# A change to a kernel

A Trainium2 kernel in Tile for eight cores. Each change is traced through the code before it is run; then its result is given, and at the end why.

## The inputs

From the reference program:

~~~python
kernel_name = 'mk_vit_tower_d1_tok_img2048_r4_af148f'
~~~

The reference program's inputs, by name, type and shape, before any split over the cores:

~~~text
x: bfloat16 [8, 256, 64, 2]
L0_tok_log_dt: bfloat16 [256]
L0_tok_log_w_real: bfloat16 [256, 64]
L0_tok_w_imag: bfloat16 [256, 64]
L0_attn_w_q: bfloat16 [512, 2048]
L0_attn_w_k: bfloat16 [512, 512]
L0_attn_w_v: bfloat16 [512, 512]
L0_attn_w_o: bfloat16 [2048, 512]
L0_ffn_select_weight: bfloat16 [8, 512, 8]
L0_ffn_select_mean_diff: bfloat16 [8, 512]
L0_ffn_imp_center: bfloat16 [8]
L0_ffn_imp_slope: bfloat16 [8]
L0_ffn_lora_update: bfloat16 [8, 512, 8]
L0_ffn_lora_degen: bfloat16 [8, 512, 8]
L0_ffn_bias_w: bfloat16 [8, 512]
L0_ffn_debias_w: bfloat16 [8, 512]
~~~

## The kernel

This version passes the check below.

~~~python
import numpy as np
import ml_dtypes
import concourse.bass as bass
import concourse.tile as tile
from concourse import mybir
from concourse.libnrt import PhysicalAddress, get_dma_mask_from_physical, logical_to_physical_core_id
BF = mybir.dt.bfloat16
F32 = mybir.dt.float32
ACT = mybir.ActivationFunctionType
ALU = mybir.AluOpType
AX = mybir.AxisListType
ET = mybir.EngineType
MAGIC = 12582912.0
TWO_PI = 6.283185
def input_shard_spec():
    ax = ("core_a", "core_b", "hbm")
    return {
        "x": (None, ax, None, None),
        "L0_tok_log_dt": (ax,),
        "L0_tok_log_w_real": (ax, None),
        "L0_tok_w_imag": (ax, None),
    }
def bc(ap, axis, n):
    ap = ap.unsqueeze(axis)
    shape = list(ap.shape)
    shape[axis] = n
    return ap.broadcast_to(shape)
def host_consts():
    p = np.arange(128)
    ident = np.eye(128, dtype=np.float32)
    mask = np.where(p[None, :] > p[:, None], np.float32(-1e30), np.float32(0.0))
    mask = np.concatenate([np.zeros((128, 128), np.float32), mask], axis=1)
    ones = np.ones((128, 128), np.float32)
    d = p % 64
    inv = 1.0 / 10000.0 ** (np.arange(0, 128, 2, dtype=np.float64) / 128)
    ang = np.arange(256)[None, :] * inv[d][:, None]
    cos, sin = np.cos(ang), np.sin(ang)
    sgn = np.where(p < 64, 1.0, -1.0)[:, None]
    sc = 1.0 / np.sqrt(128.0)
    sin_s = sin * sgn
    blob = np.concatenate([ident, ones, mask, cos * sc, sin_s * sc, cos, sin], axis=1)
    r = p % 2
    ph = np.zeros((128, 6), np.float64)
    ph[:, 0] = np.where(r == 0, 0.25, 0.0)
    ph[:, 1] = np.where(r == 0, 0.5, 0.25)
    ph[:, 2] = 0.25
    ph[:, 3] = 0.0
    ph[:, 4] = np.where(r == 0, 0.25, 0.5)
    ph[:, 5] = np.where(r == 0, 0.5, -0.25)
    lvec = np.concatenate([np.arange(16) * 8.0, np.arange(8), np.arange(4) * 128.0])
    f = np.zeros((128, 64), np.float64)
    f[:, 0:28] = lvec[None, :]
    f[:, 28:34] = ph
    f[:, 34:40] = ph * TWO_PI
    f[:, 40] = 1e-5
    f[:, 41] = np.float64(TWO_PI) * 0.25
    f[:, 42:50] = 8.0 - np.arange(8)[None, :]
    perm = np.zeros((128, 128), np.float32)
    perm[p ^ 1, p] = np.where(r == 0, -1.0, 1.0)
    blob = np.concatenate([ident, perm, blob[:, 128:]], axis=1)
    return blob.astype(ml_dtypes.bfloat16), f.astype(np.float32)
def kernel(tc, ins, outs):
    nc = tc.nc
    out = outs[0]
    V, S, G, T, SY = nc.vector, nc.scalar, nc.gpsimd, nc.tensor, nc.sync
    x, log_dt, lwr, wim = ins["x"], ins["L0_tok_log_dt"], ins["L0_tok_log_w_real"], ins["L0_tok_w_imag"]
    wq, wk, wv, wo = (ins["L0_attn_w_" + c] for c in "qkvo")
    fsel, fmean, fcen, fslo, fupd, fdeg, fbias, fdeb = (
        ins["L0_ffn_" + n] for n in ("select_weight", "select_mean_diff", "imp_center", "imp_slope",
                                     "lora_update", "lora_degen", "bias_w", "debias_w"))
    cb_np, cf_np = host_consts()
    cb_d = nc.inline_tensor(cb_np)
    cf_d = nc.inline_tensor(cf_np)
    groups = [list(range(8))]
    with (
        tc.sbuf_pool(name="w", bufs=1) as wp,
        tc.sbuf_pool(name="wk", bufs=2) as kp,
        tc.sbuf_pool(name="xs", bufs=6) as xp_,
        tc.psum_pool(name="mm", bufs=2) as pm,
        tc.psum_pool(name="sc", bufs=2) as psc,
        tc.psum_pool(name="pt", bufs=2) as ppt,
        tc.psum_pool(name="po", bufs=1) as ppo,
        tc.psum_pool(name="acc", bufs=1) as pac,
    ):
        S.preload_act_table_set("natural_log_exp_and_others")
        ldt = wp.tile([32, 1], BF, name="ldt")
        wrw = wp.tile([32, 64], BF, name="wrw")
        wiw = wp.tile([32, 64], BF, name="wiw")
        xt = wp.tile([128, 2, 128], BF, name="xt")
        cf = wp.tile([128, 64], F32, name="cf")
        cb0 = wp.tile([128, 384], BF, name="cb0")
        cb = wp.tile([128, 1280], BF, name="cb")
        SY.dma_start(out=ldt[:], in_=log_dt[:].unsqueeze(1))
        SY.dma_start(out=wrw[:], in_=lwr[:, :])
        SY.dma_start(out=wiw[:], in_=wim[:, :])
        SY.dma_start(out=cf[:], in_=cf_d[:, :])
        SY.dma_start(out=xt[:], in_=x[:, :, :, :].flatten().rearrange("(t p f) -> p t f", t=2, p=128))
        SY.dma_start(out=cb0[:], in_=cb_d[:, 0:384])
        ident, perm, ones = (cb0[:, 128 * i:128 * i + 128] for i in range(3))
        maskb = cb[:, 0:256]
        cosk, sink, cosq, sinq = (cb[:, 256 + 256 * i:512 + 256 * i] for i in range(4))
        eps = cf[:, 40:41]
        wk_s = wp.tile([128, 4, 512], BF, name="wk_s")
        wv_s = wp.tile([128, 4, 512], BF, name="wv_s")
        wq_s = wp.tile([128, 4, 2048], BF, name="wq_s")
        wo_s = wp.tile([128, 16, 512], BF, name="wo_s")
        SY.dma_start(out=wk_s[:], in_=wk.rearrange("(b p) d -> p b d", p=128))
        SY.dma_start(out=cb[:], in_=cb_d[:, 384:1664])
        SY.dma_start(out=wv_s[:], in_=wv.rearrange("(b p) d -> p b d", p=128))
        for i in range(4):
            SY.dma_start(out=wq_s[:, i, :], in_=wq[128 * i:128 * i + 128, :])
        order = tc.manual_schedule(engines={ET.PE, ET.DVE, ET.Activation, ET.Pool})
        order.__enter__()
        w1cm = tc.sbuf_pool(name="w1", bufs=1)
        w1 = w1cm.__enter__()
        identf = w1.tile([32, 32], F32, name="identf")
        G.memset(identf[:], 0.0)
        G.affine_select(out=identf[:], in_=identf[:], pattern=[[-1, 32]], compare_op=ALU.not_equal, fill=1.0,
                        base=0, channel_multiplier=1)
        dt_ = w1.tile([32, 1], F32, name="dt_")
        en = w1.tile([32, 64], F32, name="en")
        S.activation(out=dt_[:], in_=ldt[:], func=ACT.Exp)
        S.activation(out=en[:], in_=wrw[:], func=ACT.Exp)
        nat = w1.tile([32, 4, 64, 2], F32, name="nat")
        w2 = w1.tile([32, 64], F32, name="w2")
        w3 = w1.tile([32, 64], F32, name="w3")
        V.tensor_scalar(nat[:, 1], bc(en[:], 2, 2), dt_[:], -1.0, ALU.mult, ALU.mult)
        V.tensor_scalar(nat[:, 0], bc(wiw[:], 2, 2), dt_[:], 1.0 / (2.0 * np.pi), ALU.mult, ALU.mult)
        G.tensor_tensor(w2[:], en[:], en[:], ALU.mult)
        G.tensor_tensor(w3[:], wiw[:], wiw[:], ALU.mult)
        G.tensor_tensor(w2[:], w2[:], w3[:], ALU.add)
        tps = [(pm, "mm"), (pm, "mm"), (psc, "s"), (psc, "s")]
        tq = w1.tile([128, 4, 32], F32, name="tq")
        def nat_t(i, eng):
            pool_, tag_ = tps[i]
            tp = pool_.tile([128, 32], F32, name=f"tp{i}", tag=tag_)
            T.transpose(tp[:], nat[:, i].rearrange("h n r -> h (n r)"), identf[:])
            if eng is S:
                S.copy(tq[:, i, :], tp[:])
            else:
                eng.tensor_copy(tq[:, i, :], tp[:])
        nat_t(1, V)
        nat_t(0, V)
        lvec = cf[:, 0:28]
        tt = w1.tile([128, 28, 32], F32, name="tt")
        ee = w1.tile([128, 28, 32], BF, name="ee")
        aa = w1.tile([128, 28, 32], F32, name="aa")
        er_t = w1.tile([128, 32], F32, name="er_t")
        er = er_t[:]
        kk = w1.tile([128, 2, 28, 32], F32, name="kk")
        dd = w1.tile([128, 2, 28, 32], F32, name="dd")
        ss = w1.tile([128, 2, 28, 32], BF, name="ss")
        tab = w1.tile([128, 2, 28, 32], BF, name="tab")
        rng = [(0, 16), (0, 16), (16, 24), (16, 24), (24, 28), (24, 28)]
        def scaled(dst, i, lo, hi, eng):
            eng.tensor_tensor(dst[:, lo:hi, :], bc(tq[:, i, :], 1, hi - lo), bc(lvec[:, lo:hi], 2, 32), ALU.mult)
        def trig(*gs):
            for g in gs:
                lo, hi = rng[g]
                V.tensor_scalar(kk[:, g % 2, lo:hi, :], tt[:, lo:hi, :], cf[:, 28 + g:29 + g], MAGIC, ALU.add, ALU.add)
            for g in gs:
                lo, hi = rng[g]
                V.scalar_tensor_tensor(dd[:, g % 2, lo:hi, :], kk[:, g % 2, lo:hi, :], MAGIC, tt[:, lo:hi, :],
                                       ALU.subtract, ALU.subtract)
        def sin(g):
            lo, hi = rng[g]
            return S.activation(out=ss[:, g % 2, lo:hi, :], in_=dd[:, g % 2, lo:hi, :], func=ACT.Sin,
                                scale=-TWO_PI, bias=cf[:, 34 + g:35 + g])
        scaled(tt, 0, 0, 16, V)
        scaled(aa, 1, 16, 28, G)
        scaled(aa, 1, 0, 16, V)
        scaled(tt, 0, 16, 28, G)
        S.activation(out=er, in_=tq[:, 1, :], func=ACT.Exp)
        S.activation(out=w3[:], in_=w2[:], func=ACT.Ln)
        S.activation(out=w2[:], in_=w3[:], func=ACT.Exp, scale=-1.0)
        S.activation(out=ee[:, 16:28, :], in_=aa[:, 16:28, :], func=ACT.Exp)
        S.activation(out=ee[:, 0:16, :], in_=aa[:, 0:16, :], func=ACT.Exp)
        G.tensor_tensor(nat[:, 2], bc(en[:], 2, 2), bc(w2[:], 2, 2), ALU.mult)
        G.tensor_tensor(nat[:, 3], bc(wiw[:], 2, 2), bc(w2[:], 2, 2), ALU.mult)
        trig(0)
        trig(2, 3)
        trig(4, 5)
        sin(0)
        sin(2)
        z1 = w1.tile([128, 6, 32], F32, name="z1")
        S.activation(out=z1[:, 0, :], in_=dd[:, 0, 17, :], func=ACT.Sin, scale=-TWO_PI, bias=cf[:, 36:37])
        sin(3)
        S.activation(out=z1[:, 1, :], in_=dd[:, 1, 17, :], func=ACT.Sin, scale=-TWO_PI)
        nat_t(2, S)
        nat_t(3, S)
        xps = [ppt.tile([128, 256], BF, name=f"xps{i}", tag="pt") for i in range(2)]
        xdup = w1.tile([128, 2, 2, 64, 2], BF, name="xdup")
        xd = w1.tile([128, 2, 256], BF, name="xd")
        xv = xt[:].rearrange("p t (n r) -> p t n r", r=2)
        for comp in range(2):
            G.tensor_copy(xdup[:, comp], bc(xv[:, :, :, comp], 3, 2))
            for ti in range(2):
                T.transpose(xps[comp][:, 128 * ti:128 * ti + 128],
                            xdup[:, comp, ti].rearrange("p n r -> p (n r)"), ident)
        V.tensor_tensor(tab[:, 0, 0:16, :], ss[:, 0, 0:16, :], ee[:, 0:16, :], ALU.mult)
        xvp = ppo.tile([128, 16, 32], F32, name="xvp", tag="po")
        T.matmul(xvp[:], perm, tab[:, 0, 0:16, :], start=True, stop=True)
        V.tensor_tensor(tab[:, :, 16:24, :], ss[:, :, 16:24, :], bc(ee[:, 16:24, :], 1, 2), ALU.mult)
        sin(4)
        sin(5)
        S.copy(tab[:, 1, 0:16, :], xvp[:])
        for comp in range(2):
            S.copy(xd[:, comp, :], xps[comp][:])
        S.preload_act_table_set("natural_log_exp_and_others")
        NQ = 4
        HQ = 32 // NQ
        zab = [[w1.tile([128, 16, 8, HQ], BF, name=f"z{v}{hh}") for hh in range(NQ)] for v in range(2)]
        def zprod(v, hh):
            hs = slice(HQ * hh, HQ * hh + HQ)
            (G if hh == NQ - 1 else V).tensor_tensor(zab[v][hh][:], bc(tab[:, v, 0:16, hs], 2, 8), bc(tab[:, v, 16:24, hs], 1, 16), ALU.mult)
        zprod(0, NQ - 1)
        zprod(1, NQ - 1)
        V.tensor_tensor(z1[:, 3, :], z1[:, 0, :], er, ALU.mult)
        V.scalar_tensor_tensor(z1[:, 4, :], z1[:, 1, :], 2.0, er, ALU.mult, ALU.mult)
        V.tensor_scalar(z1[:, 3, :], z1[:, 3, :], -1.0, 2.0, ALU.add, ALU.mult)
        zprod(0, 0)
        fr = w1.tile([128, 4, 32], F32, name="fr")
        V.tensor_tensor(fr[:, 0:2, :], bc(z1[:, 3, :], 1, 2), tq[:, 2:4, :], ALU.mult)
        V.tensor_tensor(fr[:, 2:4, :], bc(z1[:, 4, :], 1, 2), tq[:, 2:4, :], ALU.mult)
        V.tensor_tensor(tab[:, :, 24:28, :], ss[:, :, 24:28, :], bc(ee[:, 24:28, :], 1, 2), ALU.mult)
        fq = w1.tile([128, 2, 32], BF, name="fq")
        V.tensor_tensor(fq[:, 0, :], fr[:, 3, :], fr[:, 0, :], ALU.subtract)
        V.scalar_tensor_tensor(fq[:, 1, :], fr[:, 2, :], -1.0, fr[:, 1, :], ALU.mult, ALU.subtract)
        zprod(1, 0)
        g1 = w1.tile([128, 2, 4, 32], BF, name="g1")
        g2 = w1.tile([128, 2, 4, 32], BF, name="g2")
        gg = w1.tile([128, 2, 4, 32], BF, name="gg")
        V.tensor_tensor(g1[:], tab[:, :, 24:28, :], bc(bc(fq[:, 0, :], 1, 4), 1, 2), ALU.mult)
        V.tensor_tensor(g2[:], tab[:, :, 24:28, :], bc(bc(fq[:, 1, :], 1, 4), 1, 2), ALU.mult)
        V.tensor_tensor(gg[:, 0], g1[:, 0], g2[:, 1], ALU.add)
        V.tensor_tensor(gg[:, 1], g1[:, 1], g2[:, 0], ALU.subtract)
        r1 = w1.tile([128, 8, 4, 32], BF, name="r1")
        r2 = w1.tile([128, 8, 4, 32], BF, name="r2")
        xdv = xd[:].rearrange("p k (c h) -> p k c h", c=8)
        V.tensor_tensor(r1[:], bc(xdv[:, 0], 2, 4), bc(gg[:, 0], 1, 8), ALU.mult)
        V.tensor_tensor(r2[:], bc(xdv[:, 1], 2, 4), bc(gg[:, 1], 1, 8), ALU.mult)
        V.tensor_tensor(r1[:], r1[:], r2[:], ALU.add)
        send = wp.tile([128, 8, 4, 32], BF, name="send")
        for hh in range(NQ):
            if 0 < hh < NQ - 1:
                zprod(0, hh)
                zprod(1, hh)
            pool_, tag_ = tps[hh]
            ps = pool_.tile([128, HQ, 32], F32, name=f"s1_{hh}", tag=tag_)
            for h in range(HQ):
                rhs = r1[:, :, :, HQ * hh + h].rearrange("p c b -> p (c b)")
                for v in range(2):
                    T.matmul(ps[:, h, :], zab[v][hh][:, :, :, h].rearrange("p i j -> p (i j)"), rhs,
                             start=(v == 0), stop=(v == 1))
            S.copy(send[:, :, :, HQ * hh:HQ * hh + HQ], ps[:].rearrange("p h (c b) -> p c b h", c=8))
        order.__exit__(None, None, None)
        w1cm.__exit__(None, None, None)
        xr = wp.tile([128, 8, 128], BF, name="xr")
        with tc.collective(replica_groups=groups, shared_outs=[xr[:]], sems=1) as cc:
            (recv,) = cc.sems
            inc = cc.remote_dma_broadcast_einops(xr[:], send[:].rearrange("p c b h -> p c (b h)"),
                                                 remote_sem=recv, rearrange="R p S f -> S p R f")
            cc.wait_inc(recv, inc, acquire=[xr[:]])
        xrv = xr[:].rearrange("p r (b h) -> p r b h", b=4)
        xrb = xr[:].rearrange("p r (b h) -> p b r h", b=4)
        xm = wp.tile([128, 4, 256], BF, name="xm")
        sq = wp.tile([128, 4, 256], BF, name="sq")
        xc = wp.tile([128, 4, 256], BF, name="xc")
        s1 = psc.tile([128, 256], F32, name="ln_s1", tag="s")
        for b in range(4):
            T.matmul(s1[:], ones, xrv[:, :, b, :], start=(b == 0), stop=(b == 3))
        first = None
        for b in range(4):
            i_ = V.scalar_tensor_tensor(xm[:, b, :].rearrange("p (r h) -> p r h", r=8),
                                        s1[:].rearrange("p (r h) -> p r h", r=8), -1.0 / 512, xrb[:, b],
                                        ALU.mult, ALU.add)
            first = first or i_
            S.activation(out=sq[:, b, :], in_=xm[:, b, :], func=ACT.Square)
        G.tensor_copy(xc[:].rearrange("p b (r h) -> p b r h", r=8), xrb)
        def after_a2a(ins_):
            tc.add_manual_dep(ins_.ins, first.ins.name, mybir.DependencyInfo(
                mybir.DependencyClass.Sync, mybir.DependencyReason.DATA), reason="load behind the exchange")
        for i in range(4):
            after_a2a(SY.dma_start(out=wo_s[:, 4 * i:4 * i + 4, :],
                                   in_=wo[512 * i:512 * i + 512, :].rearrange("(b p) d -> p b d", p=128)))
        wf = wp.tile([128, 4, 144], BF, name="wf")
        dg = wp.tile([128, 4, 8, 9], BF, name="dg")
        md = wp.tile([24, 512], BF, name="md")
        rhs72 = wp.tile([72, 512], BF, name="rhs72")
        cs = wp.tile([1, 16], BF, name="cs")
        G.memset(wf[:, :, 64:136], 0.0)
        wfs = wf[:, :, 0:64].rearrange("p b (n s) -> p b n s", n=8)
        wfu = wf[:, :, 64:136].rearrange("p b (n s) -> p b n s", n=8)
        with nc.allow_non_contiguous_dma("ffn weights"):
            for b in range(4):
                sl = slice(128 * b, 128 * b + 128)
                after_a2a(SY.dma_start(out=wfs[:, b], in_=fsel[:, sl, :].rearrange("n p s -> p n s")))
                after_a2a(SY.dma_start(out=wfu[:, b, :, 0:8], in_=fupd[:, sl, :].rearrange("n p s -> p n s")))
                after_a2a(SY.dma_start(out=dg[:, b, :, 0:8], in_=fdeg[:, sl, :].rearrange("n p s -> p n s")))
        after_a2a(SY.dma_start(out=md[0:8, :], in_=fmean[:, :]))
        after_a2a(SY.dma_start(out=md[8:16, :], in_=fdeb[:, :]))
        after_a2a(SY.dma_start(out=md[16:24, :], in_=fbias[:, :]))
        after_a2a(SY.dma_start(out=cs[:, 0:8], in_=fcen[:].unsqueeze(0)))
        after_a2a(SY.dma_start(out=cs[:, 8:16], in_=fslo[:].unsqueeze(0)))
        lpcm = tc.sbuf_pool(name="late", bufs=1)
        lp = lpcm.__enter__()
        kT = lp.tile([128, 4, 256], BF, name="kT")
        kR = lp.tile([128, 4, 256], BF, name="kR")
        qA = [lp.tile([128, 2, 256], BF, name=f"qA{i}") for i in range(8)]
        qB = [lp.tile([128, 2, 256], BF, name=f"qB{i}") for i in range(8)]
        v_s = [lp.tile([128, 512], BF, name=f"v{i}") for i in range(2)]
        def proj_mm(w, col0):
            ps = pm.tile([128, 2, 256], F32, name="pj", tag="mm")
            for j in range(2):
                for b in range(4):
                    T.matmul(ps[:, j, :], w[:, b, col0 + 128 * j:col0 + 128 * j + 128], xm[:, b, :],
                             start=(b == 0), stop=(b == 3))
            xs = xp_.tile([128, 2, 256], BF, name="rp_x")
            S.copy(xs[:], ps[:])
            return xs
        def rope(xs, dst, cosT, sinT, add_eng):
            ta = kp.tile([128, 2, 256], BF, name="rp_a")
            tb = kp.tile([128, 2, 256], BF, name="rp_b")
            V.tensor_tensor(tb[0:64], xs[64:128], bc(sinT[64:128], 1, 2), ALU.mult)
            V.tensor_tensor(tb[64:128], xs[0:64], bc(sinT[0:64], 1, 2), ALU.mult)
            V.tensor_tensor(ta[:], xs[:], bc(cosT, 1, 2), ALU.mult)
            add_eng.tensor_tensor(dst, ta[:], tb[:], ALU.add)
        xk = [proj_mm(wk_s, 0)]
        s2 = psc.tile([128, 256], F32, name="ln_s2", tag="s")
        for b in range(4):
            T.matmul(s2[:], ones, sq[:, b, :], start=(b == 0), stop=(b == 3))
        s2t = ppo.tile([128, 2], F32, name="ln_s2t", tag="po")
        for i in range(2):
            for b in range(4):
                T.matmul(s2t[:, i:i + 1], sq[:, b, 128 * i:128 * i + 128], ones[:, 0:1], start=(b == 0), stop=(b == 3))
        rs = wp.tile([128, 256], BF, name="rs")
        lnv1 = wp.tile([128, 258], F32, name="lnv1")
        rt = wp.tile([128, 2], F32, name="rt")
        S.activation(out=lnv1[:, 0:256], in_=s2[:], func=ACT.Ln, bias=eps, scale=1.0 / 512)
        S.activation(out=rs[:], in_=lnv1[:, 0:256], func=ACT.Exp, scale=-0.5)
        tbl = wp.tile([128, 4, 256], BF, name="tbl")
        V.tensor_tensor(tbl[:, 0:2], cb[:, 256:768].rearrange("p (k t) -> p k t", k=2), bc(rs[:], 1, 2), ALU.mult)
        xk.append(proj_mm(wk_s, 256))
        S.activation(out=lnv1[:, 256:258], in_=s2t[:], func=ACT.Ln, bias=eps, scale=1.0 / 512)
        S.activation(out=rt[:], in_=lnv1[:, 256:258], func=ACT.Exp, scale=-0.5)
        xq = {}
        def q_proj(g):
            xq[g] = [proj_mm(wq_s, 512 * g + 256 * i) for i in range(2)]
        def q_rope(g, eng):
            for i in range(2):
                V.tensor_tensor(qA[2 * g + i][:], xq[g][i][:], bc(tbl[:, 2], 1, 2), ALU.mult)
                eng.tensor_tensor(qB[2 * g + i][:], xq[g][i][:], bc(tbl[:, 3], 1, 2), ALU.mult)
        def k_rope(i):
            ks = slice(2 * i, 2 * i + 2)
            rope(xk[i], kT[:, ks, :], tbl[:, 0], tbl[:, 1], V)
            V.tensor_copy(kR[0:64, ks, :], kT[64:128, ks, :])
            V.tensor_scalar(kR[64:128, ks, :], kT[0:64, ks, :], -1.0, None, ALU.mult)
        def v_proj():
            for i in range(2):
                ps = pm.tile([128, 512], F32, name="pv", tag="mm")
                for b in range(4):
                    T.matmul(ps[:], xm[:, b, 128 * i:128 * i + 128], wv_s[:, b, :], start=(b == 0), stop=(b == 3))
                S.activation(out=v_s[i][:], in_=ps[:], func=ACT.Copy, scale=rt[:, i:i + 1])
        def q_half(g, i):
            xq.setdefault(g, []).append(proj_mm(wq_s, 512 * g + 256 * i))
        k_rope(0)
        V.tensor_tensor(tbl[:, 2:4], cb[:, 768:1280].rearrange("p (k t) -> p k t", k=2), bc(rs[:], 1, 2), ALU.mult)
        q_proj(0)
        q_rope(0, V)
        q_proj(1)
        k_rope(1)
        q_rope(1, G)
        q_half(2, 0)
        oT = lp.tile([128, 16, 256], BF, name="oT")
        fin = []
        mt = wp.tile([128, 4, 24], BF, name="mt")
        pr = wp.tile([128, 4, 144], BF, name="pr")
        csb = wp.tile([128, 24], F32, name="csb")
        kc = wp.tile([128, 144], F32, name="kc")
        wm = wp.tile([128, 144], F32, name="wm")
        wc = wp.tile([128, 4, 144], BF, name="wc")
        def prep_a():
            mps = ppt.tile([128, 4, 24], BF, name="mps", tag="pt")
            for b in range(4):
                T.transpose(mps[:, b, :], md[:, 128 * b:128 * b + 128], ident[0:24, 0:24])
            V.tensor_scalar(mt[:], mps[:], -1.0, None, ALU.mult)
            G.tensor_scalar(dg[:, :, :, 8], mt[:, :, 16:24], -1.0, None, ALU.mult)
            G.tensor_scalar(wf[:, :, 136:144], mt[:, :, 0:8], 2.0, None, ALU.mult)
            prs = pr[:, :, 0:64].rearrange("p b (n s) -> p b n s", n=8)
            pru = pr[:, :, 64:136].rearrange("p b (n s) -> p b n s", n=8)
            for b in range(4):
                G.tensor_tensor(prs[:, b], wfs[:, b], bc(mt[:, b, 0:8], 2, 8), ALU.mult)
                G.tensor_tensor(pru[:, b], wfu[:, b], bc(mt[:, b, 8:16], 2, 9), ALU.mult)
            G.tensor_tensor(pr[:, :, 136:144], mt[:, :, 0:8], mt[:, :, 0:8], ALU.mult)
        def prep_b():
            dps = ppt.tile([72, 512], BF, name="dps", tag="pt")
            for b in range(4):
                T.transpose(dps[:, 128 * b:128 * b + 128], dg[:, b].rearrange("p n s -> p (n s)"), ident)
            V.tensor_copy(rhs72[:], dps[:])
            cps = ppo.tile([128, 16], F32, name="cps", tag="po")
            T.matmul(cps[:], ones[0:1, :], cs[:], start=True, stop=True)
            V.tensor_copy(csb[:, 0:16], cps[:])
            G.tensor_tensor(csb[:, 16:24], csb[:, 0:8], csb[:, 8:16], ALU.mult)
            G.tensor_scalar(csb[:, 8:16], csb[:, 8:16], -1.0, None, ALU.mult)
        def prep_c():
            kps = ppo.tile([128, 2, 144], F32, name="kps", tag="po")
            for b in range(4):
                T.matmul(kps[:, 0], ones, pr[:, b, :], start=(b == 0), stop=(b == 3))
            for b in range(4):
                T.matmul(kps[:, 1], ones, wf[:, b, :], start=(b == 0), stop=(b == 3))
            V.tensor_copy(kc[:], kps[:, 0])
            V.tensor_scalar(wm[:], kps[:, 1], 1.0 / 512, None, ALU.mult)
            V.memset(kc[:, 64:136].rearrange("p (n s) -> p n s", n=8)[:, :, 8], 1.0)
            G.tensor_tensor(wc[:], wf[:], bc(wm[:], 1, 4), ALU.subtract)
        def ffn_a(t_, h2):
            d = {}
            hb = kp.tile([128, 512], BF, name="hb")
            S.copy(hb[:], h2[:])
            st = kp.tile([128, 6], F32, name="st")
            mv = kp.tile([128, 2], F32, name="mv")
            V.bn_stats(st[:], h2[:])
            V.bn_aggr(mv[:], st[:])
            if t_ == 0:
                hf = kp.tile([128, 512], F32, name="hf")
                S.copy(hf[:], h2[:])
            else:
                hf = h2
            lnv = kp.tile([128, 4], F32, name="lnv")
            rstd = lnv[:, 1:2]
            S.activation(out=lnv[:, 0:1], in_=mv[:, 1:2], func=ACT.Ln, bias=eps)
            S.activation(out=rstd, in_=lnv[:, 0:1], func=ACT.Exp, scale=-0.5)
            xp = ppt.tile([128, 512], BF, name="xp", tag="pt")
            for b in range(4):
                T.transpose(xp[:, 128 * b:128 * b + 128], hb[:, 128 * b:128 * b + 128], ident)
            hT = kp.tile([128, 512], BF, name="hT")
            V.tensor_copy(hT[:], xp[:])
            n0 = lnv[:, 2:3]
            G.tensor_tensor(lnv[:, 3:4], mv[:, 1:2], rstd, ALU.mult)
            G.tensor_tensor(n0, lnv[:, 3:4], rstd, ALU.mult)
            G.tensor_scalar(n0, n0, 512.0, None, ALU.mult)
            return hT, hf, mv, rstd, n0
        def ffn_b(t_, hT, hf, mv, rstd, n0):
            fp = ppo.tile([128, 144], F32, name="fp", tag="po")
            for b in range(4):
                T.matmul(fp[:], hT[:, 128 * b:128 * b + 128], wc[:, b, :], start=(b == 0), stop=(b == 3))
            fs = kp.tile([128, 144], F32, name="fs")
            V.scalar_tensor_tensor(fs[:], fp[:], rstd, kc[:], ALU.mult, ALU.add)
            sm = kp.tile([128, 8, 8], F32, name="sm")
            V.tensor_scalar(sm[:, 1, :], fs[:, 136:144], n0, None, ALU.add)
            a2 = kp.tile([128, 8, 8], F32, name="a2")
            fsv = fs[:, 0:64].rearrange("p (n s) -> p n s", n=8)
            V.tensor_tensor(a2[:], fsv, fsv, ALU.mult)
            V.reciprocal(sm[:, 1, :], sm[:, 1, :])
            V.tensor_reduce(sm[:, 0, :], a2[:], AX.X, ALU.add)
            V.tensor_tensor(sm[:, 1, :], sm[:, 1, :], csb[:, 8:16], ALU.mult)
            V.tensor_tensor(sm[:, 0, :], sm[:, 0, :], sm[:, 1, :], ALU.mult)
            V.tensor_tensor(sm[:, 0, :], sm[:, 0, :], csb[:, 16:24], ALU.add)
            S.activation(out=sm[:, 2, :], in_=sm[:, 0, :], func=ACT.Exp)
            return hf, mv, rstd, fs, sm
        def ffn_c(t_, hf, mv, rstd, fs, sm):
            V.tensor_scalar(sm[:, 2, :], sm[:, 2, :], 1e38, 1.0, ALU.min, ALU.add)
            V.reciprocal(sm[:, 2, :], sm[:, 2, :])
            gm = kp.tile([128, 6], F32, name="gm")
            V.tensor_reduce(gm[:, 0:1], sm[:, 2, :], AX.X, ALU.max)
            G.tensor_scalar(gm[:, 2:3], gm[:, 0:1], -1.0, 1.0, ALU.mult, ALU.add)
            G.tensor_tensor(gm[:, 3:4], gm[:, 2:3], rstd, ALU.mult)
            G.tensor_scalar(gm[:, 4:5], gm[:, 3:4], 1.0, None, ALU.add)
            G.tensor_tensor(gm[:, 5:6], gm[:, 3:4], mv[:, 0:1], ALU.mult)
            G.tensor_scalar(gm[:, 5:6], gm[:, 5:6], -1.0, None, ALU.mult)
            hx = kp.tile([128, 512], F32, name="hx")
            S.activation(out=hx[:], in_=hf[:], func=ACT.Identity, scale=gm[:, 4:5], bias=gm[:, 5:6])
            V.scalar_tensor_tensor(sm[:, 3, :], sm[:, 2, :], gm[:, 0:1], cf[:, 42:50], ALU.is_ge, ALU.mult)
            V.tensor_reduce(gm[:, 1:2], sm[:, 3, :], AX.X, ALU.max)
            V.tensor_scalar(sm[:, 4, :], sm[:, 3, :], gm[:, 1:2], gm[:, 0:1], ALU.is_ge, ALU.mult)
            mk = kp.tile([128, 8, 9], BF, name="mk")
            V.tensor_tensor(mk[:], fs[:, 64:136].rearrange("p (n s) -> p n s", n=8), bc(sm[:, 4, :], 2, 9), ALU.mult)
            mkp = ppt.tile([72, 128], BF, name="mkp", tag="pt")
            T.transpose(mkp[:], mk[:].rearrange("p n s -> p (n s)"), ident)
            mkT = kp.tile([72, 128], BF, name="mkT")
            V.tensor_copy(mkT[:], mkp[:])
            yp = ppo.tile([128, 512], F32, name="yp", tag="po")
            T.matmul(yp[:], mkT[:], rhs72[:], start=True, stop=True)
            fo = kp.tile([128, 512], BF, name="fo")
            V.tensor_tensor(fo[:], hx[:], yp[:], ALU.add)
            fin.append(fo)
        items = [(t_, g) for t_ in range(2) for g in range(4)]
        prob, trans, acc = {}, {}, {}
        def scores(i):
            t_, g = items[i]
            ts, nk, hps = slice(128 * t_, 128 * t_ + 128), 128 * (t_ + 1), 4 // (t_ + 1)
            nm = kp.tile([128, 4], F32, name="nm")
            rsum = kp.tile([128, 4], F32, name="rsum")
            pe = kp.tile([128, 4, nk], BF, name=f"pe{t_}")
            for jj in range(4 // hps):
                sA = psc.tile([128, hps, nk], F32, name="sA", tag="s")
                ns = kp.tile([128, hps, nk], F32, name="ns", tag="ns")
                for j2 in range(hps):
                    j = jj * hps + j2
                    T.matmul(sA[:, j2, :], qA[2 * g + j // 2][:, j % 2, ts], kT[:, g, 0:nk], start=True, stop=False)
                    T.matmul(sA[:, j2, :], qB[2 * g + j // 2][:, j % 2, ts], kR[:, g, 0:nk], start=False, stop=True)
                for j2 in range(hps):
                    j = jj * hps + j2
                    V.tensor_tensor_reduce(ns[:, j2, :], sA[:, j2, :], maskb[:, 256 - nk:256], -1.0, 3.0e38,
                                           ALU.add, ALU.min, nm[:, j:j + 1])
                    S.activation(out=pe[:, j, :], in_=ns[:, j2, :], func=ACT.Exp, scale=-1.0,
                                 bias=nm[:, j:j + 1], accum_out=rsum[:, j:j + 1])
            prob[i] = pe, rsum
        def normalise(i):
            pe, rsum = prob[i]
            rinv = kp.tile([128, 4], F32, name="rinv")
            V.reciprocal(rinv[:], rsum[:])
            for j in range(4):
                V.tensor_scalar(pe[:, j, :], pe[:, j, :], rinv[:, j:j + 1], None, ALU.mult)
        def transposes(i):
            t_, g = items[i]
            pe, _ = prob[i]
            pp = ppt.tile([128, t_ + 1, 4, 128], BF, name="pp", tag="pt")
            for j in range(4):
                for blk in range(t_ + 1):
                    T.transpose(pp[:, blk, j, :], pe[:, j, 128 * blk:128 * blk + 128], ident)
            pts = kp.tile([128, t_ + 1, 4, 128], BF, name=f"pts{t_}")
            V.tensor_copy(pts[:], pp[:])
            trans[i] = pts
        def pv(i):
            t_, g = items[i]
            vs, ts = slice(128 * g, 128 * g + 128), slice(128 * t_, 128 * t_ + 128)
            o0 = ppo.tile([128, 4, 128], F32, name="o0", tag="po")
            for blk in range(t_ + 1):
                T.matmul(o0[:], v_s[blk][:, vs], trans[i][:, blk], start=(blk == 0), stop=(blk == t_))
            S.copy(oT[:, 4 * g:4 * g + 4, ts], o0[:])
        def out_proj(i):
            t_, g = items[i]
            ts = slice(128 * t_, 128 * t_ + 128)
            if g == 0:
                acc[t_] = pac.tile([128, 512], F32, name="h2", tag="acc")
            h2 = acc[t_]
            for h in range(4 * g, 4 * g + 4):
                T.matmul(h2[:], oT[:, h, ts], wo_s[:, h, :], start=(h == 0), stop=(h == 15), skip_group_check=True)
            if g == 0:
                for b in range(4):
                    T.matmul(h2[:, 128 * b:128 * b + 128], xc[:, b, ts], ident,
                             start=False, stop=False, skip_group_check=True)
        scores(0)
        q_half(2, 1)
        v_proj()
        st0 = None
        for i in range(10):
            if i < 8:
                normalise(i)
            if i + 1 < 8:
                scores(i + 1)
            if 0 <= i - 2 < 8 and i < 8:
                out_proj(i - 2)
            if i == 5:
                st0 = ffn_a(0, acc[0])
            if i < 8:
                transposes(i)
            if i + 2 < 4:
                q_rope(i + 2, G)
            if i + 3 < 4:
                q_proj(i + 3)
            if 0 <= i - 1 < 8:
                pv(i - 1)
            if i >= 8:
                out_proj(i - 2)
            if i == 1:
                prep_a()
            if i == 2:
                prep_b()
            if i == 3:
                prep_c()
            if i == 6:
                st0 = ffn_b(0, *st0)
            if i == 7:
                ffn_c(0, *st0)
        ffn_c(1, *ffn_b(1, *ffn_a(1, acc[1])))
        allf = lp.tile([128, 2, 8, 512], BF, name="allf")
        with tc.collective(replica_groups=groups, shared_outs=[allf[:]], sems=2) as cc:
            for arm in tc.SwitchCoreId([mybir.EngineType.Pool, mybir.EngineType.SP], n=128):
                rank = arm.logical % 8
                root = arm.logical - rank
                phys = logical_to_physical_core_id(root, arm.node_id_4)
                pa = PhysicalAddress.from_phys(phys, node_id=arm.node_id_4)
                masks = {}
                for r in range(1, 8):
                    src = logical_to_physical_core_id(root + r, arm.node_id_4)
                    masks[r] = get_dma_mask_from_physical(src, phys)
                if rank:
                    for t_ in range(2):
                        cc.remote_dma(allf[:, t_, rank, :], fin[t_][:], remote_sem=cc.sems[t_],
                                      pid=pa.pnc, routing_id=pa.rid, dma_engine_mask=masks[rank])
                else:
                    cc.wait_entry_barrier(synchronizes=[allf[:]])
                    tot = sum(bin(m).count("1") for m in masks.values())
                    for t_ in range(2):
                        SY.dma_start(out=out[0, 128 * t_:128 * t_ + 128, :], in_=fin[t_][:])
                        cc.wait_inc(cc.sems[t_], tot, acquire=[allf[:, t_, 1:8, :]])
                        SY.dma_start(out=out[1:8, 128 * t_:128 * t_ + 128, :].rearrange("c p l -> p c l"),
                                     in_=allf[:, t_, 1:8, :])
        lpcm.__exit__(None, None, None)
~~~

## The check

Each version is built for the chip and then run in the instruction-level simulator with its race detector on. The run must end, and the outputs must be finite and agree with the reference within bounds. A version can fail by a data race, a semaphore race, a deadlock, NaN or inf, wrong values, a read of memory that it has not written, or a refusal by the build. The simulator fills memory that was never written with NaN and refuses most reads of bytes that still belong to an earlier tile. Tile gives a tile its slot at its first write; tiles of one tag take their slots in the order in which the code first writes them, while other ready work may be reordered; a deadlock over slots is found when the kernel is built.

## Change 1, to the kernel above

~~~diff
--- before.py
+++ after.py
@@ -78,9 +78,9 @@
         tc.sbuf_pool(name="xs", bufs=6) as xp_,
         tc.psum_pool(name="mm", bufs=2) as pm,
         tc.psum_pool(name="sc", bufs=2) as psc,
-        tc.psum_pool(name="pt", bufs=2) as ppt,
+        tc.psum_pool(name="pt", bufs=1) as ppt,
         tc.psum_pool(name="po", bufs=1) as ppo,
-        tc.psum_pool(name="acc", bufs=1) as pac,
+        tc.psum_pool(name="acc", bufs=2) as pac,
     ):
         S.preload_act_table_set("natural_log_exp_and_others")
         ldt = wp.tile([32, 1], BF, name="ldt")
@@ -288,9 +288,9 @@
         md = wp.tile([24, 512], BF, name="md")
         rhs72 = wp.tile([72, 512], BF, name="rhs72")
         cs = wp.tile([1, 16], BF, name="cs")
-        G.memset(wf[:, :, 64:136], 0.0)
+        G.memset(wf[:, :, 72:144], 0.0)
         wfs = wf[:, :, 0:64].rearrange("p b (n s) -> p b n s", n=8)
-        wfu = wf[:, :, 64:136].rearrange("p b (n s) -> p b n s", n=8)
+        wfu = wf[:, :, 72:144].rearrange("p b (n s) -> p b n s", n=8)
         with nc.allow_non_contiguous_dma("ffn weights"):
             for b in range(4):
                 sl = slice(128 * b, 128 * b + 128)
@@ -385,13 +385,13 @@
                 T.transpose(mps[:, b, :], md[:, 128 * b:128 * b + 128], ident[0:24, 0:24])
             V.tensor_scalar(mt[:], mps[:], -1.0, None, ALU.mult)
             G.tensor_scalar(dg[:, :, :, 8], mt[:, :, 16:24], -1.0, None, ALU.mult)
-            G.tensor_scalar(wf[:, :, 136:144], mt[:, :, 0:8], 2.0, None, ALU.mult)
+            G.tensor_scalar(wf[:, :, 64:72], mt[:, :, 0:8], 2.0, None, ALU.mult)
             prs = pr[:, :, 0:64].rearrange("p b (n s) -> p b n s", n=8)
-            pru = pr[:, :, 64:136].rearrange("p b (n s) -> p b n s", n=8)
+            pru = pr[:, :, 72:144].rearrange("p b (n s) -> p b n s", n=8)
             for b in range(4):
                 G.tensor_tensor(prs[:, b], wfs[:, b], bc(mt[:, b, 0:8], 2, 8), ALU.mult)
                 G.tensor_tensor(pru[:, b], wfu[:, b], bc(mt[:, b, 8:16], 2, 9), ALU.mult)
-            G.tensor_tensor(pr[:, :, 136:144], mt[:, :, 0:8], mt[:, :, 0:8], ALU.mult)
+            G.tensor_tensor(pr[:, :, 64:72], mt[:, :, 0:8], mt[:, :, 0:8], ALU.mult)
         def prep_b():
             dps = ppt.tile([72, 512], BF, name="dps", tag="pt")
             for b in range(4):
@@ -410,79 +410,100 @@
                 T.matmul(kps[:, 1], ones, wf[:, b, :], start=(b == 0), stop=(b == 3))
             V.tensor_copy(kc[:], kps[:, 0])
             V.tensor_scalar(wm[:], kps[:, 1], 1.0 / 512, None, ALU.mult)
-            V.memset(kc[:, 64:136].rearrange("p (n s) -> p n s", n=8)[:, :, 8], 1.0)
+            V.memset(kc[:, 72:144].rearrange("p (n s) -> p n s", n=8)[:, :, 8], 1.0)
             G.tensor_tensor(wc[:], wf[:], bc(wm[:], 1, 4), ALU.subtract)
         def ffn_a(t_, h2):
-            d = {}
             hb = kp.tile([128, 512], BF, name="hb")
-            S.copy(hb[:], h2[:])
+            S.copy(hb[:, 0:256], h2[:, 0:256])
+            V.tensor_copy(hb[:, 256:512], h2[:, 256:512])
             st = kp.tile([128, 6], F32, name="st")
             mv = kp.tile([128, 2], F32, name="mv")
             V.bn_stats(st[:], h2[:])
             V.bn_aggr(mv[:], st[:])
-            if t_ == 0:
-                hf = kp.tile([128, 512], F32, name="hf")
-                S.copy(hf[:], h2[:])
-            else:
-                hf = h2
-            lnv = kp.tile([128, 4], F32, name="lnv")
-            rstd = lnv[:, 1:2]
-            S.activation(out=lnv[:, 0:1], in_=mv[:, 1:2], func=ACT.Ln, bias=eps)
-            S.activation(out=rstd, in_=lnv[:, 0:1], func=ACT.Exp, scale=-0.5)
+            ln = kp.tile([128, 8], F32, name="ln")
+            rstd = ln[:, 1:2]
+            S.activation(out=ln[:, 0:1], in_=mv[:, 1:2], func=ACT.Ln, bias=eps)
+            S.activation(out=rstd, in_=ln[:, 0:1], func=ACT.Exp, scale=-0.5)
             xp = ppt.tile([128, 512], BF, name="xp", tag="pt")
             for b in range(4):
                 T.transpose(xp[:, 128 * b:128 * b + 128], hb[:, 128 * b:128 * b + 128], ident)
             hT = kp.tile([128, 512], BF, name="hT")
-            V.tensor_copy(hT[:], xp[:])
-            n0 = lnv[:, 2:3]
-            G.tensor_tensor(lnv[:, 3:4], mv[:, 1:2], rstd, ALU.mult)
-            G.tensor_tensor(n0, lnv[:, 3:4], rstd, ALU.mult)
-            G.tensor_scalar(n0, n0, 512.0, None, ALU.mult)
-            return hT, hf, mv, rstd, n0
-        def ffn_b(t_, hT, hf, mv, rstd, n0):
+            S.copy(hT[:, 0:256], xp[:, 0:256])
+            V.tensor_copy(hT[:, 256:512], xp[:, 256:512])
             fp = ppo.tile([128, 144], F32, name="fp", tag="po")
             for b in range(4):
                 T.matmul(fp[:], hT[:, 128 * b:128 * b + 128], wc[:, b, :], start=(b == 0), stop=(b == 3))
+            n0, mr, nr, r1_, nmr = (ln[:, i:i + 1] for i in range(2, 7))
+            V.tensor_scalar(mr, mv[:, 0:1], rstd, None, ALU.mult)
+            V.tensor_scalar(nr, rstd, -1.0, None, ALU.mult)
+            V.tensor_scalar(r1_, rstd, 1.0, None, ALU.add)
+            V.tensor_scalar(nmr, mr, -1.0, None, ALU.mult)
+            V.scalar_tensor_tensor(n0, mv[:, 1:2], 512.0, rstd, ALU.mult, ALU.mult)
+            V.tensor_tensor(n0, n0, rstd, ALU.mult)
+            x2n = kp.tile([128, 512], BF, name="x2n")
+            hx = kp.tile([128, 512], F32, name="hx")
+            S.activation(out=x2n[:], in_=h2[:], func=ACT.Identity, scale=nr, bias=mr)
+            S.activation(out=hx[:], in_=h2[:], func=ACT.Identity, scale=r1_, bias=nmr)
+            return fp, rstd, n0, x2n, hx
+        def ffn_b(t_, fp, rstd, n0, x2n, hx):
             fs = kp.tile([128, 144], F32, name="fs")
-            V.scalar_tensor_tensor(fs[:], fp[:], rstd, kc[:], ALU.mult, ALU.add)
+            V.scalar_tensor_tensor(fs[:, 0:72], fp[:, 0:72], rstd, kc[:, 0:72], ALU.mult, ALU.add)
             sm = kp.tile([128, 8, 8], F32, name="sm")
-            V.tensor_scalar(sm[:, 1, :], fs[:, 136:144], n0, None, ALU.add)
             a2 = kp.tile([128, 8, 8], F32, name="a2")
             fsv = fs[:, 0:64].rearrange("p (n s) -> p n s", n=8)
             V.tensor_tensor(a2[:], fsv, fsv, ALU.mult)
+            V.tensor_scalar(sm[:, 1, :], fs[:, 64:72], n0, None, ALU.add)
+            V.tensor_reduce(sm[:, 0, :], a2[:], AX.X, ALU.add)
             V.reciprocal(sm[:, 1, :], sm[:, 1, :])
-            V.tensor_reduce(sm[:, 0, :], a2[:], AX.X, ALU.add)
-            V.tensor_tensor(sm[:, 1, :], sm[:, 1, :], csb[:, 8:16], ALU.mult)
+            V.tensor_tensor(sm[:, 0, :], sm[:, 0, :], csb[:, 8:16], ALU.mult)
             V.tensor_tensor(sm[:, 0, :], sm[:, 0, :], sm[:, 1, :], ALU.mult)
             V.tensor_tensor(sm[:, 0, :], sm[:, 0, :], csb[:, 16:24], ALU.add)
             S.activation(out=sm[:, 2, :], in_=sm[:, 0, :], func=ACT.Exp)
-            return hf, mv, rstd, fs, sm
-        def ffn_c(t_, hf, mv, rstd, fs, sm):
+            V.scalar_tensor_tensor(fs[:, 72:144], fp[:, 72:144], rstd, kc[:, 72:144], ALU.mult, ALU.add)
+            yp = ppt.tile([128, 512], F32, name="yp", tag="pt")
+            T.matmul(yp[:], ident, x2n[:], start=True, stop=False)
+            return fs, sm, yp, hx
+        def ffn_c(t_, fs, sm, yp, hx):
             V.tensor_scalar(sm[:, 2, :], sm[:, 2, :], 1e38, 1.0, ALU.min, ALU.add)
-            V.reciprocal(sm[:, 2, :], sm[:, 2, :])
-            gm = kp.tile([128, 6], F32, name="gm")
-            V.tensor_reduce(gm[:, 0:1], sm[:, 2, :], AX.X, ALU.max)
-            G.tensor_scalar(gm[:, 2:3], gm[:, 0:1], -1.0, 1.0, ALU.mult, ALU.add)
-            G.tensor_tensor(gm[:, 3:4], gm[:, 2:3], rstd, ALU.mult)
-            G.tensor_scalar(gm[:, 4:5], gm[:, 3:4], 1.0, None, ALU.add)
-            G.tensor_tensor(gm[:, 5:6], gm[:, 3:4], mv[:, 0:1], ALU.mult)
-            G.tensor_scalar(gm[:, 5:6], gm[:, 5:6], -1.0, None, ALU.mult)
-            hx = kp.tile([128, 512], F32, name="hx")
-            S.activation(out=hx[:], in_=hf[:], func=ACT.Identity, scale=gm[:, 4:5], bias=gm[:, 5:6])
-            V.scalar_tensor_tensor(sm[:, 3, :], sm[:, 2, :], gm[:, 0:1], cf[:, 42:50], ALU.is_ge, ALU.mult)
+            gm = kp.tile([128, 4], F32, name="gm")
+            V.tensor_reduce(gm[:, 0:1], sm[:, 2, :], AX.X, ALU.min)
+            V.scalar_tensor_tensor(sm[:, 3, :], sm[:, 2, :], gm[:, 0:1], cf[:, 42:50], ALU.is_le, ALU.mult)
             V.tensor_reduce(gm[:, 1:2], sm[:, 3, :], AX.X, ALU.max)
-            V.tensor_scalar(sm[:, 4, :], sm[:, 3, :], gm[:, 1:2], gm[:, 0:1], ALU.is_ge, ALU.mult)
             mk = kp.tile([128, 8, 9], BF, name="mk")
-            V.tensor_tensor(mk[:], fs[:, 64:136].rearrange("p (n s) -> p n s", n=8), bc(sm[:, 4, :], 2, 9), ALU.mult)
-            mkp = ppt.tile([72, 128], BF, name="mkp", tag="pt")
+            V.scalar_tensor_tensor(mk[:], bc(sm[:, 3, :], 2, 9), gm[:, 1:2],
+                                   fs[:, 72:144].rearrange("p (n s) -> p n s", n=8), ALU.is_ge, ALU.mult)
+            V.reciprocal(gm[:, 2:3], gm[:, 0:1])
+            mkp = ppo.tile([72, 128], BF, name="mkp", tag="po")
             T.transpose(mkp[:], mk[:].rearrange("p n s -> p (n s)"), ident)
             mkT = kp.tile([72, 128], BF, name="mkT")
             V.tensor_copy(mkT[:], mkp[:])
-            yp = ppo.tile([128, 512], F32, name="yp", tag="po")
-            T.matmul(yp[:], mkT[:], rhs72[:], start=True, stop=True)
+            T.matmul(yp[:], mkT[:], rhs72[:], start=False, stop=True)
             fo = kp.tile([128, 512], BF, name="fo")
-            V.tensor_tensor(fo[:], hx[:], yp[:], ALU.add)
+            V.scalar_tensor_tensor(fo[:], yp[:], gm[:, 2:3], hx[:], ALU.mult, ALU.add)
             fin.append(fo)
+        allf = [lp.tile([128, 8, 512], BF, name=f"allf{t_}") for t_ in range(2)]
+        cccm = tc.collective(replica_groups=groups, shared_outs=[allf[0][:], allf[1][:]], sems=2)
+        def gather(t_, cc):
+            tok = slice(128 * t_, 128 * t_ + 128)
+            for arm in tc.SwitchCoreId([ET.Pool, ET.SP], n=128):
+                rank = arm.logical % 8
+                root = arm.logical - rank
+                phys = logical_to_physical_core_id(root, arm.node_id_4)
+                pa = PhysicalAddress.from_phys(phys, node_id=arm.node_id_4)
+                masks = {}
+                for r in range(1, 8):
+                    src = logical_to_physical_core_id(root + r, arm.node_id_4)
+                    masks[r] = get_dma_mask_from_physical(src, phys)
+                if rank:
+                    cc.remote_dma(allf[t_][:, rank, :], fin[t_][:], remote_sem=cc.sems[t_],
+                                  pid=pa.pnc, routing_id=pa.rid, dma_engine_mask=masks[rank])
+                else:
+                    if t_ == 0:
+                        cc.wait_entry_barrier(synchronizes=[allf[0][:], allf[1][:]])
+                    tot = sum(bin(m).count("1") for m in masks.values())
+                    SY.dma_start(out=out[0, tok, :], in_=fin[t_][:])
+                    cc.wait_inc(cc.sems[t_], tot, acquire=[allf[t_][:, 1:8, :]])
+                    SY.dma_start(out=out[1:8, tok, :].rearrange("c p l -> p c l"), in_=allf[t_][:, 1:8, :])
         items = [(t_, g) for t_ in range(2) for g in range(4)]
         prob, trans, acc = {}, {}, {}
         def scores(i):
@@ -573,28 +594,9 @@
                 st0 = ffn_b(0, *st0)
             if i == 7:
                 ffn_c(0, *st0)
+                cc = cccm.__enter__()
+                gather(0, cc)
         ffn_c(1, *ffn_b(1, *ffn_a(1, acc[1])))
-        allf = lp.tile([128, 2, 8, 512], BF, name="allf")
-        with tc.collective(replica_groups=groups, shared_outs=[allf[:]], sems=2) as cc:
-            for arm in tc.SwitchCoreId([mybir.EngineType.Pool, mybir.EngineType.SP], n=128):
-                rank = arm.logical % 8
-                root = arm.logical - rank
-                phys = logical_to_physical_core_id(root, arm.node_id_4)
-                pa = PhysicalAddress.from_phys(phys, node_id=arm.node_id_4)
-                masks = {}
-                for r in range(1, 8):
-                    src = logical_to_physical_core_id(root + r, arm.node_id_4)
-                    masks[r] = get_dma_mask_from_physical(src, phys)
-                if rank:
-                    for t_ in range(2):
-                        cc.remote_dma(allf[:, t_, rank, :], fin[t_][:], remote_sem=cc.sems[t_],
-                                      pid=pa.pnc, routing_id=pa.rid, dma_engine_mask=masks[rank])
-                else:
-                    cc.wait_entry_barrier(synchronizes=[allf[:]])
-                    tot = sum(bin(m).count("1") for m in masks.values())
-                    for t_ in range(2):
-                        SY.dma_start(out=out[0, 128 * t_:128 * t_ + 128, :], in_=fin[t_][:])
-                        cc.wait_inc(cc.sems[t_], tot, acquire=[allf[:, t_, 1:8, :]])
-                        SY.dma_start(out=out[1:8, 128 * t_:128 * t_ + 128, :].rearrange("c p l -> p c l"),
-                                     in_=allf[:, t_, 1:8, :])
+        gather(1, cc)
+        cccm.__exit__(None, None, None)
         lpcm.__exit__(None, None, None)
~~~

### Trace

**Step 1. The diff by hunk.**
- Pools: `pt` goes from two slots to one, `acc` from one to two. Banks are 2+2+1+1+2 = 8, as before.
- Weight layout: `wf`, `wfu`, `pr`, `pru` and the `kc` memset move the 9-wide block to columns 72:144 and the mean block to 64:72.
- `ffn_a`: split copies, tile `ln` [128, 8], `fp` (tag `po`) moved here, new `x2n` and `hx`; `hf` is gone.
- `ffn_b`: `fs` is written in two halves; `yp` moves to tag `pt` and opens its accumulation here.
- `ffn_c`: minimum of denominators, `mkp` moves to tag `po`, second matmul into `yp`, new final expression.
- `allf` becomes two tiles; the collective is entered at i = 7, with `gather(0)` there and `gather(1)` at the end.

**Step 2. Every user of tag `pt`, now with one slot.** In code order these are `xps0`, `xps1`, `pp` of items 0 and 1, `mps`, then `pp` tiles mixed with `dps`, `xp`, `yp`, and finally the `xp` and `yp` of t_ = 1. `xps` is built as `[ppt.tile([128, 256], BF, name=f"xps{i}", tag="pt") for i in range(2)]`. A tile takes its slot at its first write, so building the list is harmless. The first writes are the transposes.

**Step 3. Can `xps1` get the slot?** The unchanged loop is:
`for comp in range(2): G.tensor_copy(xdup[:, comp], ...)`, then for each ti `T.transpose(xps[comp][:, 128 * ti:...], ...)`.
Trip comp = 0 writes `xps0` with two transposes and takes the only slot. Trip comp = 1 has its first transpose into `xps1`, which needs that slot released. The only reader of `xps0` is `S.copy(xd[:, comp, :], xps[comp][:])` with comp = 0, so the slot is free only after that ScalarE copy.

**Step 4. What stands before that copy on ScalarE?** After the transposes the code has:
- VectorE: `V.tensor_tensor(tab[:, 0, 0:16, :], ...)`.
- TensorE: `T.matmul(xvp[:], perm, tab[:, 0, 0:16, :], start=True, stop=True)`.
- ScalarE: `sin(4)`, `sin(5)`, `S.copy(tab[:, 1, 0:16, :], xvp[:])`, then the two `xd` copies.

The copy of `xvp` needs the `xvp` matmul, and it stands ahead of the `xd` copies on ScalarE. The `xvp` matmul in turn stands behind all four `xps` transposes on TensorE.

**Step 5. Could reordering break this?** Were TensorE free to take the `xvp` matmul before the `xps1` transposes, or ScalarE the first `xd` copy before the `xvp` copy, the chain would open. This region lies between `order = tc.manual_schedule(engines={ET.PE, ET.DVE, ET.Activation, ET.Pool})` with `order.__enter__()` and the later `order.__exit__(None, None, None)`. PE and Activation are both named, so the printed call gives these engines the written order. The Trainium skill says that ScalarE is strict FIFO and that TensorE's MATMULs start and complete in program order, with only LDWEIGHTS pulled ahead; a transpose is a MATMUL with transpose mode on. Nothing in the queue can swap them later.

The cycle is then:
1. TensorE: the first `xps1` transpose waits for the `xps0` slot.
2. The slot waits for ScalarE's `xd[:, 0]` copy.
3. That copy stands behind the ScalarE copy of `xvp`.
4. The `xvp` copy waits for the `xvp` matmul.
5. That matmul stands behind the first `xps1` transpose.

With two slots, item 1 has no wait, because `xps1` owns the second bank. The hunk `pt` bufs=2 to bufs=1 removes exactly that.

**Step 6. Other `pt` holds, outside the manual region.** At i = 6 `yp` is opened by `T.matmul(yp[:], ident, x2n[:], start=True, stop=False)` and freed by `fo` in `ffn_c(0)` at i = 7. Between them `transposes(7)` wants the slot for `pp`. Does `ffn_c(0)` need `pp` of item 7? It needs `sm`, `fs`, `hx` and the `po` slot for `mkp`. That slot follows `o0` of `pv(6)`, which reads `trans[6]`, already made before `yp`. With reordering allowed here, `ffn_c(0)` can run first, so no second cycle is visible.

**Step 7. `po` holds.** `fp` is written at i = 5 ahead of `o0` of `pv(4)`, and is last read by the `fs` lines of `ffn_b(0)` at i = 6. Those lines need `fp`, `rstd` and `kc` only, not `pv(4)` or `pv(5)`. `pts1` has two slots, so `pts` of item 6 waits for `pv(4)`, which waits for `fs`; `fs` waits for neither. It closes under free ordering.

**Step 8. Column layout.** `wf` now has 0:64 select, 64:72 mean and 72:144 update, the last with 9 columns for each n. The memset zeroes 72:144 before `wfu[:, b, :, 0:8]` is loaded, and `wf[:, :, 64:72]` is written in `prep_a`. `pr` writes 0:64, 72:144 and 64:72, all 144 columns. `kc` gets 1.0 in column 8 of each 9, and `fs[:, 64:72]` and `fs[:, 72:144]` match. Every column has a writer.

**Step 9. Arithmetic.** The old output was h2(1 + (1−g)r) − mean·r·(1−g) + g·y. The new `hx` is h2(1+r) − mean·r, and `x2n` is −r·h2 + mean·r. With `yp` = x2n + y and 1/min(denominator) = g, `fo` = g·yp + hx gives the same value. `is_le` against the minimum selects the same entries that `is_ge` against the maximum selected. `n0` is 512·var·r·r, as before. `ln` columns 0 to 6 are each written before they are read.

**Step 10. Operands.** `fo` reads one PSUM tensor, `yp`, with `hx` in SBUF. The fp32 `yp` is 2 KiB, one bank. Its two matmuls use start then accumulate, and no other tile lives in that bank meanwhile, so the written-bits stand. `acc` with two slots gives each `h2` its own bank, so `hx` and `x2n` may read `acc[0]` while `out_proj(4)` starts.

**Step 11. Gather.** Each `allf` tile is 8 KiB per partition, 16 KiB together, as before. Semaphore t_ serves tile t_ only. Core 0 waits the entry barrier in the t_ = 0 arm, and that wait names both tiles. The senders' behaviour across two switch blocks inside one collective is not shown in printed lines; no fault follows from them.

**Step 12. Weighing.** The FFN rewrite and the split gather close on the lines quoted. The fault is at the pool line: one `pt` slot cannot hold `xps0` and `xps1`, whose copies are written after the `xvp` round trip in a region of fixed order. It is certain on every schedule that keeps that order, and it comes earlier than everything else changed. The forecast is a deadlock over the `pt` slot, to be found when the kernel is built. The remaining doubt is whether the manual schedule might still move the `xvp` matmul ahead.

Verdict before the run: it deadlocks (chance of passing: 9 in 100).

### Result

The version deadlocked.

~~~text
concourse.bass_interp.DeadlockException: Deadlock detected!
Tile xps1_216 (needed by I-223, InstMatmult from kernel.py::198) is waiting for a slot of tag 'pt' of pool 'pt' (bufs=1); all of that tag's slots are held by xps0_215.
If the tiles on a line above must be live at the same time, raise bufs= for their tag or give some of them another tag.
Core 0, ins I-224, InstMatmult from kernel.py::198 deadlocked waiting for instruction I-223, InstMatmult from kernel.py::198 to start in instruction I-224
Core 0, ins I-227, InstMatmult from kernel.py::202 deadlocked waiting for instruction I-224, InstMatmult from kernel.py::198 to start in instruction I-227
Core 0, ins I-231, InstTensorCopy from kernel.py::206 deadlocked waiting for instruction I-227, InstMatmult from kernel.py::202 to complete in instruction I-231
Core 0, ins I-232, InstTensorCopy from kernel.py::208 deadlocked waiting for instruction I-231, InstTensorCopy from kernel.py::206 to start in instruction I-232
Core 0, ins I-233, InstTensorCopy from kernel.py::208 deadlocked waiting for instruction I-223, InstMatmult from kernel.py::198 to complete in instruction I-233
Core 0, ins I-233, InstTensorCopy from kernel.py::208 deadlocked waiting for instruction I-224, InstMatmult from kernel.py::198 to complete in instruction I-233
Core 0, ins I-233, InstTensorCopy from kernel.py::208 deadlocked waiting for instruction I-232, InstTensorCopy from kernel.py::208 to start in instruction I-233
Core 0, ins I-234, InstLoadActFuncSet from kernel.py::209 deadlocked waiting for instruction I-233, InstTensorCopy from kernel.py::208 to start in instruction I-234
Core 0, ins I-244, InstTensorTensor from kernel.py::215 deadlocked waiting for instruction I-231, InstTensorCopy from kernel.py::206 to complete in instruction I-244
Core 0, ins I-256, InstTensorTensor from kernel.py::215 deadlocked waiting for instruction I-231, InstTe
~~~

## Trying a fix

Steps 3 to 5 found this: I-223 is the first transpose into xps1_216, xps0_215 holds the one pt slot, and I-227, I-231 and I-232 are the xvp matmul, its copy and the first xd copy. The pair needs two slots; the idle acc tag now has them.

~~~diff
--- before.py
+++ after.py
@@ -189,5 +189,5 @@
         nat_t(2, S)
         nat_t(3, S)
-        xps = [ppt.tile([128, 256], BF, name=f"xps{i}", tag="pt") for i in range(2)]
+        xps = [pac.tile([128, 256], BF, name=f"xps{i}", tag="acc") for i in range(2)]
         xdup = w1.tile([128, 2, 2, 64, 2], BF, name="xdup")
         xd = w1.tile([128, 2, 256], BF, name="xd")
~~~

Both xps tiles get a bank in acc, so no transpose waits for an xd copy and the written order can stand. The h2 tiles come much later and open with start=True, and the total stays at eight banks. The remaining risk is a second fault: the single pt slot shared by yp and pp of item 7, or the two switch blocks inside one collective. Steps 6 and 7 hold on a recount, so a pass is likelier. Chance of passing: 77 in 100.

The patched version gave wrong values.

~~~text
AssertionError: relative error 2.196944e-02 > 2e-2
assert 0.021969437514163567 < 0.02
~~~

### A second try, on top of the first

The run shows the first fault gone: both xps tiles have slots, and a numerical fault that it hid now shows, 2.196944e-02 against 2e-2. The old output took the normalised h2 through hx, an F32 tile, with one scale gm[:, 4:5]. Change 1 splits that term: hx carries the full part in F32, and gm[:, 2:3] times x2n takes g of it away, but x2n is BF. Its rounding enters fo scaled by g and is not matched in hx, also where g is near 1 and the two parts should cancel. Step 9 compared exact algebra only. The message names no tile; x2n is the likely cause, since the other rewritten lines keep their old precision. A repair has to keep the low part. ident is BF, so a BF pair, rounded value plus remainder, suits both matmul operands and keeps the accumulation in yp.

~~~diff
--- before.py
+++ after.py
@@ -441,7 +441,10 @@
             V.scalar_tensor_tensor(n0, mv[:, 1:2], 512.0, rstd, ALU.mult, ALU.mult)
             V.tensor_tensor(n0, n0, rstd, ALU.mult)
-            x2n = kp.tile([128, 512], BF, name="x2n")
+            x2f = kp.tile([128, 512], F32, name="x2f")
+            x2n = kp.tile([128, 2, 512], BF, name="x2n")
             hx = kp.tile([128, 512], F32, name="hx")
-            S.activation(out=x2n[:], in_=h2[:], func=ACT.Identity, scale=nr, bias=mr)
+            S.activation(out=x2f[:], in_=h2[:], func=ACT.Identity, scale=nr, bias=mr)
+            V.tensor_copy(x2n[:, 0], x2f[:])
+            V.tensor_tensor(x2n[:, 1], x2f[:], x2n[:, 0], ALU.subtract)
             S.activation(out=hx[:], in_=h2[:], func=ACT.Identity, scale=r1_, bias=nmr)
             return fp, rstd, n0, x2n, hx
@@ -462,5 +465,6 @@
             V.scalar_tensor_tensor(fs[:, 72:144], fp[:, 72:144], rstd, kc[:, 72:144], ALU.mult, ALU.add)
             yp = ppt.tile([128, 512], F32, name="yp", tag="pt")
-            T.matmul(yp[:], ident, x2n[:], start=True, stop=False)
+            T.matmul(yp[:], ident, x2n[:, 0], start=True, stop=False)
+            T.matmul(yp[:], ident, x2n[:, 1], start=False, stop=False)
             return fs, sm, yp, hx
         def ffn_c(t_, fs, sm, yp, hx):
~~~

The pair carries the term almost to F32, so fo should return near the precision of the version that passes. Three matmuls accumulate into yp, the first alone with start=True. The new tiles add 6 KiB per partition over two buffers, which a count of the pools leaves room for. The risk is that the excess comes from elsewhere, such as a changed choice at a near tie in is_le, or that the old margin was already thin. Chance of passing: 66 in 100.

The patched version passed the check.

The run confirms that with both `xps` tiles in `acc` and `x2n` as a BF pair, the build ends and the error is within 2e-2; the patched version was not run on a chip. Both patches cure, and the one-slot `pt` and the split gather stay. The second adds one TensorE matmul and two VectorE operations for each t_, and 6 KiB per partition in all. The new error was not printed, so the margin is unknown.

## Why change 1 failed

The rule that decides the first fault comes from the code and the message: in a region under `tc.manual_schedule(engines={ET.PE, ...})` a tile of a tag with one slot, whose slot is released only by an instruction behind the next tile's first write, can never hand it over. Before the change `bufs=2` gave each `xps` tile its own slot, so the same written order was harmless.

The second fault has another rule. Where a term is split into a full part and a part that takes a share of it away, each part's rounding reaches the output unless both round alike and the share is 1. `x2n` was rounded to BF while `hx` stayed F32, so the rounding of `x2n`, times g, stayed in `fo`. Before the change one `S.activation` with `scale=gm[:, 4:5]` formed the whole term in F32 and nothing had to cancel. The passing run, which changed only the precision of that operand, bears this out.

On a chip. The build stops while the instructions are being ordered, so no program exists and nothing reaches a chip.

The trace in hindsight. The forecast of a deadlock was right, and by the real cause; steps 3 to 5 decided it. The result settles the doubt left in step 12: the manual schedule did not move the `xvp` matmul ahead.

A second fault was hidden behind it. Step 9 says that `fo` "gives the same value"; that holds in exact algebra, but not after `x2n` is rounded to BF, and step 12 took the FFN rewrite as sound. The forecast of the first try also looked for a second fault in slots and switch blocks, not in the arithmetic.

Steps 6 and 7 rest on free reordering outside the manual region. The runs of both patched versions reached the comparison of values with one `pt` slot and one `po` slot, so no deadlock stood there. The split gather, whose senders step 11 left to lines not printed, passed in the patched version.

To carry over. When a pool's `bufs` is lowered, list every tile of that tag in the whole kernel, including unchanged parts, and inside a manually ordered region check that no reader of a tile depends, by queue order or by data, on the first write of the tile that is to take its slot. When a formula is rewritten, follow the dtype of each new intermediate as well as the algebra, above all where two parts are meant to cancel.
